# A change to a kernel

A Trainium2 kernel in raw Bass. Each change is traced through the code before it is run; then its result is given, and at the end why.

## The inputs

From the reference program:

~~~python
kernel_name = 'mk_macaron_d2_jaxref_r8_0a67de'
~~~

The reference program's inputs, by name, type and shape:

~~~text
L0_attn_hidden_states: float32 [16, 256, 256]
L0_attn_Wq: float32 [256, 1024]
L0_attn_Wk: float32 [256, 1024]
L0_attn_Wv: float32 [256, 2048]
L0_attn_Wg: float32 [256, 2048]
L0_attn_Ws: float32 [256, 1024]
L0_attn_Wo: float32 [2048, 256]
L0_attn_g_norm_weight: float32 [128]
L0_ffn_gate_w: float32 [64, 256]
L0_ffn_w_gate: float32 [64, 256, 128]
L0_ffn_w_up: float32 [64, 256, 128]
L0_ffn_w_down: float32 [64, 128, 256]
L1_attn_Wi: float32 [256, 256]
L1_attn_Wf: float32 [256, 256]
L1_attn_Wg: float32 [256, 256]
L1_attn_Wo: float32 [256, 256]
L1_attn_gnorm_w: float32 [256]
L1_ffn_lut: float32 [16]
L1_ffn_gate_idx: int32 [688, 256]
L1_ffn_up_idx: int32 [688, 256]
L1_ffn_down_idx: int32 [256, 688]
~~~

## The kernel

This version passes the check below. Parts that the changes do not touch are left out, as marked.

~~~python
from contextlib import ExitStack
import concourse.bass as bass
from concourse import mybir
F32 = mybir.dt.float32
F32R = mybir.dt.float32r
U32 = mybir.dt.uint32
I32 = mybir.dt.int32
ALU = mybir.AluOpType
ACT = mybir.ActivationFunctionType
AX = mybir.AxisListType
P = 128
D = 256
DC = D // P
B, T = 16, 256
NTOK = B * T
NTILE = NTOK // P
E, F, CAP = 64, 128, 128
H, DK, DV, M = 16, 64, 128, 64
INTER = 688
NLUT = 16
FT = -(-INTER // P)
# ... lines 22 to 24 left out
PIECE = 2048
EPS = 1e-5
ROW = D + E
class Mem:
# ... lines 29 to 31 left out
    def sb(self, name, shape, dt=F32):
        return self.ctx.enter_context(self.nc.sbuf_tensor(self.tag + name, shape, dt))
# ... lines 34 to 40 left out
    def sem(self, name):
        self.sems.append(self.ctx.enter_context(self.nc.semaphore(self.tag + name)))
        return self.sems[-1]
    def sem2(self, name):
        return [self.sem(name + "0"), self.sem(name + "1")]
# ... lines 46 to 55 left out
def constants(nc, mem):
# ... lines 57 to 68 left out
    s_set, s_cut, s_blocks, s_iota = mem.sem("c_set"), mem.sem("c_cut"), mem.sem("c_blocks"), mem.sem("c_iota")
    with nc.Block() as block:
        @block.gpsimd
        def _(pool):
# ... lines 73 to 77 left out
                                    fill=1.0, base=0, pattern=[[-1, P]], channel_multiplier=1).then_inc(s_cut, 1)
            for blk in (0, 2):
                nc.gpsimd.affine_select(out=c["causal"][:, blk, :], in_=c["causal"][:, blk, :],
                                        compare_op=ALU.is_ge, fill=0.0, base=0, pattern=[[1, P]],
                                        channel_multiplier=-1).then_inc(s_cut, 1)
            nc.gpsimd.memset(c["earlier"][:, :], 0.0).then_inc(s_blocks, 1)
            pool.wait_ge(s_blocks, 1)
            for k in range(4):
                own = slice(32 * k, 32 * k + 32)
                nc.gpsimd.memset(c["earlier"][own, own], 1.0).then_inc(s_blocks, 1)
                nc.gpsimd.iota(base_i[own, :], pattern=[[0, 1]], base=1, channel_multiplier=P).then_inc(s_iota, 1)
            pool.wait_ge(s_blocks, 5)
            pool.wait_ge(s_iota, 4)
            nc.gpsimd.iota(row_i[:, :], pattern=[[1, P]], base=0, channel_multiplier=0).then_inc(s_iota, 1)
            nc.gpsimd.iota(col_i[:, :], pattern=[[0, 1]], base=0, channel_multiplier=1).then_inc(s_iota, 1)
            nc.gpsimd.affine_select(out=c["earlier"][:, :], in_=c["earlier"][:, :], compare_op=ALU.is_ge, fill=0.0,
                                    base=-1, pattern=[[1, P]], channel_multiplier=-1).then_inc(s_cut, 1)
            pool.wait_ge(s_iota, 6)
            nc.gpsimd.tensor_copy(c["slot_row"][:, :], row_i[:, :]).then_inc(s_cut, 1)
            nc.gpsimd.tensor_copy(c["slot_col"][:, :], col_i[:, :]).then_inc(s_cut, 1)
            nc.gpsimd.tensor_copy(c["tile_base"][:, :], base_i[:, :]).then_inc(s_cut, 1)
            pool.wait_ge(s_cut, 7)
            nc.gpsimd.tensor_scalar(c["slot_half"][:, :], c["slot_col"][:, :], 0.5, None, ALU.add).then_inc(s_cut, 1)
# ... lines 101 to 107 stand in the diff
    R = 4
    EARLY = 6
    NG = E // 4
    NB = 6
    TRIPLES = (range(0, 3), range(3, 6), range(6, 8), range(8, 11), range(11, 14), range(14, 16))
    with ExitStack() as ctx:
# ... lines 114 to 120 stand in the diff
        mv = mem.sb("mv", [P, 2, 4, 2])
        ve = mem.sb("ve", [P, 2, 4])
        mean = mem.sb("mean", [P, 2, 4])
        rstd = mem.sb("rstd", [P, 2, 4])
        shift = mem.sb("shift", [P, 2, 4])
        lnT = mem.sb("lnT", [P, 2, DC, 2 * P])
        lg = mem.sb("lg", [P, 2, 2, 2, E])
        mx = mem.sb("mx", [P, 2, 4, 8])
        nm = mem.sb("nm", [P, 2, 4])
        left = mem.sb("left", [P, 2, 2, E])
        chosen = mem.sb("chosen", [P, 2, 2, E])
        ex = mem.sb("ex", [P, 2, 2, 2, E])
        den = mem.sb("den", [P, 2, 4])
        rden = mem.sb("rden", [P, 2, 4])
        cum = mem.sb("cum", [P, HALF * P])
        local = mem.sb("local", [P, NG, P + 2])
        reached = mem.sb("reached", [P, NG, CAP])
        holds = mem.sb("holds", [P, NG, CAP])
        passed = mem.sb("passed", [P, NG])
        under = mem.sb("under", [P, 2, 3, P])
        signs = mem.sb("signs", [P, 2, 3, P])
        count = mem.sb("count", [P, E])
        tbase = mem.sb("tbase", [P, E])
        fill = mem.sb("fill", [P, E])
        tok = mem.sb("tok", [P, E])
        bank = [mem.ps(f"bank{k}", [P, 512]) for k in range(NB)]
        psT = [bank[u].rearrange("p (c t) -> p c t", c=DC) for u in range(2)]
        psL = [bank[2 + u][:, 0:2 * E].rearrange("p (h e) -> p h e", h=2) for u in range(2)]
        psM = [bank[4 + u][:, 0:P] for u in range(2)]
        psG = mem.ps("psG", [P, DC, E])
        gw_here, gw_turned, gw_ready = mem.sem("gw_here"), mem.sem("gw_turned"), mem.sem("gw_ready")
        zero_set, zero_out = mem.sem("zero_set"), mem.sem("zero_out")
        x_here, x_kept, row_out = ([mem.sem(f"{n}{k}") for k in range(R)] for n in ("x_here", "x_kept", "row_out"))
        stats, moments, shifted, rstd_ok, shift_ok = (mem.sem(n) for n in ("stats", "moments", "shifted", "rstd_ok", "shift_ok"))
# ... lines 155 to 162 stand in the diff
        by_half = counts.rearrange("(e h r) -> h e r", h=2, r=HALF * P)
        by_tile = counts.rearrange("(g f h r t) -> f h r g t", f=4, h=2, r=HALF, t=P)
        def picked_bank(k):
            first = TRIPLES[k // 4][0]
            n = len(TRIPLES[k // 4])
            return bank[k % NB][:, 0:n * (P + 1)].rearrange("p (n t) -> p n t", t=P + 1), first, n, k % 4
        def of_bank(table, k):
            ps, first, n, e4 = picked_bank(k)
            return table.rearrange("p (g f) -> p g f", f=4)[:, first:first + n, e4]
        def count_back(engine, parts, r0, r1):
            for f, h in parts:
# ... lines 174 to 182 stand in the diff
            def _(sp):
                def load(j):
# ... lines 185 to 230 stand in the diff
                    act.wait_ge(shift_ok, j + 1)
                    if j >= R:
                        act.wait_ge(row_out[j % R], 32 * (j // R))
                    for u in range(2):
                        for h in range(2):
                            nc.scalar.activation(row[:, j % R, u, h, 0:D], xt[:, j % R, u, h, :], ACT.Identity,
                                                 bias=shift[:, j % 2, 2 * u + h:2 * u + h + 1],
                                                 scale=rstd[:, j % 2, 2 * u + h:2 * u + h + 1]).then_inc(normed[u], 1)
                def turned_out(j):
                    for u in range(2):
                        act.wait_ge(turned[u], 4 * j + 4)
# ... lines 242 to 247 stand in the diff
                turned_out(0)
                normalise(1)
                for j in range(NJ):
                    if j + 1 < NJ:
                        turned_out(j + 1)
                    act.wait_ge(nm_ok, j + 1)
                    if j >= 2:
                        act.wait_ge(weights, 4 * (j - 1))
                    for u in range(2):
                        for h in range(2):
                            nc.scalar.activation(ex[:, j % 2, u, h, :], lg[:, j % 2, u, h, :], ACT.Exp,
                                                 bias=nm[:, j % 2, 2 * u + h:2 * u + h + 1],
                                                 accum_out=den[:, j % 2, 2 * u + h:2 * u + h + 1]).then_inc(exps, 1)
                    if j + 2 < NJ:
                        normalise(j + 2)
                    act.wait_ge(rden_ok, j + 1)
                    for u in range(2):
# ... lines 265 to 271 stand in the diff
                    act.wait_ge(picked[1], (k + 1) // 2)
                    if k // 2 >= 2:
                        act.wait_ge(counted[1], k // 2 - 1)
                    nc.scalar.activation(of_bank(tbase[:, :], k), ps[:, :, P], ACT.Copy)
                    for r in range(n):
                        e = 4 * (first + r) + e4
                        sign = nc.scalar.activation(signs[:, (k // 2) % 2, r, :], ps[:, r, 0:P], ACT.Sign, bias=cst["slot_half"][:, 0:1], scale=-1.0,
                                                    accum_out=count[:, e:e + 1])
# ... lines 280 to 286 stand in the diff
                    pool.wait_ge(moments, 4 * j + 4)
                    if j >= 2:
                        for u in range(2):
                            pool.wait_ge(normed[u], 2 * (j - 1))
                    nc.gpsimd.tensor_scalar(ve[:, k, :], mv[:, k, :, 1], EPS, None, ALU.add).then_inc(shifted, 1)
                    nc.gpsimd.tensor_scalar(mean[:, k, :], mv[:, k, :, 0], -1.0, None, ALU.mult).then_inc(shifted, 1)
                    pool.wait_ge(shifted, 2 * j + 2)
                    nc.gpsimd.tensor_tensor(out=rstd[:, k, :], in0=ve[:, k, :], in1=cst["minus_half"][:, 0:4],
                                            op=ALU.pow).then_inc(rstd_ok, 1)
                    pool.wait_ge(rstd_ok, j + 1)
                    nc.gpsimd.tensor_tensor(out=shift[:, k, :], in0=mean[:, k, :], in1=rstd[:, k, :],
                                            op=ALU.mult).then_inc(shift_ok, 1)
                pool.wait_ge(lo_ok, 1)
                pool.wait_ge(passed_ok, 1)
                nc.gpsimd.tensor_tensor(out=local[:, NG // 2:NG, 0:P], in0=local[:, NG // 2:NG, 0:P],
                                        in1=local[:, NG // 2:NG, P + 1].unsqueeze(2).to_broadcast([P, NG // 2, P]),
                                        op=ALU.add).then_inc(spread, 1)
            @block.vector
            def _(dve):
                def moments_of(j):
                    dve.wait_ge(x_here[j % R], 32 * (j // R) + 32)
                    if j >= 2:
                        dve.wait_ge(shift_ok, j - 1)
                    for k in range(4):
                        nc.vector.bn_stats(bs[:, j % 2, k, :], xt[:, j % R, k // 2, k % 2, :]).then_inc(stats, 1)
# ... lines 312 to 338 left out
                for j in range(NJ):
                    choose(j)
                    if j + 2 < NJ:
# ... lines 342 to 344 left out
                    for u in range(2):
                        dve.wait_ge(maskT[u], j + 1)
                        at = slice((2 * j + u) * P, (2 * j + u + 1) * P)
                        nc.vector.tensor_tensor_scan(cum[:, at], cst["causal"][:, 1, :], psM[u][:, :], 0.0,
                                                     ALU.mult, ALU.add).then_inc(keyed[u], 1)
                dve.wait_ge(lo_ps, 1)
                dve.wait_ge(base_set, 1)
                nc.vector.tensor_copy(local[:, :, P + 1], psG[:, 0, 0:NG]).then_inc(lo_ok, 1)
                dve.wait_ge(lo_ok, 1)
                nc.vector.tensor_tensor(out=passed[:, :], in0=local[:, :, P - 1], in1=local[:, :, P + 1], op=ALU.add).then_inc(passed_ok, 1)
                dve.wait_ge(passed_ok, 1)
# ... lines 356 to 368 left out
                for k in range(0, 4 * len(TRIPLES), 2):
                    ps, first, n, e4 = picked_bank(k)
                    dve.wait_ge(picked[0], k // 2 + 1)
# ... lines 372 to 390 left out
                nc.vector.tensor_tensor(out=slot_tok[:, :], in0=tok[:, :], in1=fill[:, :], op=ALU.add).then_inc(tabled, 1)
                dve.wait_ge(tabled, 1)
            @block.tensor
            def _(pe):
                def turn(j):
                    for u in range(2):
# ... lines 397 to 399 left out
                        for h in range(2):
                            for c in range(DC):
                                nc.tensor.transpose(psT[u][:, c, h * P:(h + 1) * P], row[:, j % R, u, h, c * P:(c + 1) * P],
# ... lines 403 to 414 left out
                for c in range(DC):
                    nc.tensor.transpose(psG[:, c, :], gw_in[:, c * P:(c + 1) * P], cst["ident"][0:E, 0:E]).then_inc(gw_turned, 1)
# ... lines 417 to 420 left out
                for j in range(NJ):
                    if j + 1 < NJ:
                        score(j + 1)
                    for u in range(2):
                        pe.wait_ge(chosen_ok[u], j + 1)
                        if j > 0:
                            pe.wait_ge(keyed[u], j)
                        nc.tensor.transpose(psM[u][:, :], chosen[:, u, :, :].rearrange("p h e -> p (h e)"),
                                            cst["ident"][:, :]).then_inc(maskT[u], 1)
                    if j + 2 < NJ:
                        turn(j + 2)
                pe.wait_ge(local_here, 16 * 16)
                nc.tensor.matmul(psG[:, 0, 0:NG], cst["earlier"][:, :], local[:, :, P - 1], start=True, stop=True).then_inc(lo_ps, 1)
                for u in range(2):
                    pe.wait_ge(keyed[u], NJ)
                for k in range(4 * len(TRIPLES)):
# ... lines 437 to 444 left out
                    mm.then_inc(picked[k % 2], 1)
        clear_semaphores(nc, mem)
def moe_experts(nc, cst, tag, rows, w_gate, w_up, w_down, slot_tok, stream_a, stream_b, pool_dma, run, wide=None, scales_here=None):
# ... lines 448 to 451 left out
    with ExitStack() as ctx:
        mem = Mem(nc, ctx, tag)
# ... lines 454 to 456 left out
        xg = mem.sb("xg", [P, U, ROW])
# ... lines 458 to 464 left out
        w_here = [mem.sem(f"w_here{k}") for k in range(V)]
        got, added = pool_dma
        got0, added0 = 16 * run * (E // U), 16 * run * (E // 2)
        down = mem.sem("down")
        turned, xgT_ok, hid, silued, gated, y_ok = (
            mem.sem2(n) for n in ("turned", "xgT_ok", "hid", "silued", "gated", "y_ok"))
        streams = [stream_a, stream_b]
        if wide:
            pieces = wide
            stage = mem.sb("stage", [P, 2, PIECE])
            piece_here, piece_high, piece_low = mem.sem2("piece_here"), mem.sem("piece_high"), mem.sem("piece_low")
# ... lines 476 to 480 left out
        def half_of(h):
            src, high, low, scale = pieces[h // 2]
            at = slice((h % 2) * (PIECE // 2), (h % 2 + 1) * (PIECE // 2))
            return stage[:, (h // 2) % 2, at], high[:, at], low[:, at], scale
        wgv = w_gate.rearrange("e (c p) f -> e p c f", p=P)
        wuv = w_up.rearrange("e (c p) f -> e p c f", p=P)
        with nc.Block() as block:
            @block.sync
            def _(sp):
                for e in range(E):
# ... lines 491 to 495 left out
                    sp.dma_start(wd[:, k, :], w_down[e]).then_inc(w_here[k], 16)
            @block.gpsimd
            def _(pool):
                def fetch(e):
                    if e >= U:
                        pool.wait_ge(y_ok[e % 2], (e - U) // 2 + 1)
                    pool.indirect_dma_start(out=xg[:, e % U, :], out_offset=None, in_=rows,
                                            in_offset=bass.IndirectOffsetOnAxis(ap=slot_tok[:, e:e + 1], axis=0)).then_inc(got[e % U], 16)
                def scatter(e):
# ... lines 505 to 508 left out
                    pool.indirect_dma_start(out=streams[u], out_offset=bass.IndirectOffsetOnAxis(ap=slot_tok[:, e:e + 1], axis=0),
# ... lines 510 to 512 left out
                for e in range(E):
                    if e + AHEAD < E:
                        fetch(e + AHEAD)
                    scatter(e)
                for u in range(2):
                    pool.wait_ge(added[u], added0 + 16 * (E // 2))
            @block.tensor
            def _(pe):
# ... lines 521 to 545 left out
                for e in range(E):
                    if e + 1 < E:
# ... lines 548 to 551 left out
                result(E - 1)
            @block.scalar
            def _(act):
# ... lines 555 to 572 left out
                for e in range(E):
                    u, n = e % 2, e // 2
                    if e + 1 < E:
# ... lines 576 to 587 left out
            def _(dve):
# ... lines 589 to 599 left out
                    dve.wait_ge(down, e + 1)
                    if e >= W:
                        dve.wait_ge(added[u], added0 + 16 * ((e - W) // 2 + 1))
                    nc.vector.tensor_scalar(y[:, e % W, :], psY[u][:, :], xg[:, k, D + e:D + e + 1], 0.5, ALU.mult, ALU.mult).then_inc(y_ok[u], 1)
                for e in range(E):
                    u, n = e % 2, e // 2
                    dve.wait_ge(silued[u], n + 1)
                    if e >= 2:
                        dve.wait_ge(down, e - 1)
                    nc.vector.tensor_tensor(out=hT[:, u, :], in0=psH[u][:, 1, :], in1=sil[:, u, :],
                                            op=ALU.mult).then_inc(gated[u], 1)
                    if e > 0:
                        weighted(e - 1)
                    if half_at(e) is not None:
                        low_part(half_at(e))
                weighted(E - 1)
        clear_semaphores(nc, mem)
def attention_weights(nc, mem, g_norm, lut):
    w = {"norm": mem.sb("g_norm", [P, 1]), "lut": mem.sb("lut_row", [P, NLUT]), "here": mem.sem("attention_weights")}
    with nc.Block() as block:
        @block.sync
        def _(sp):
            with nc.allow_non_contiguous_dma(reason="128 words, once"):
# ... lines 623 to 629 stand in the diff
    NH = HQ // 2
    N = QPB * B
    with ExitStack() as ctx:
        mem = Mem(nc, ctx, tag)
        xab = mem.sb("xab", [P, 2, TT, D])
        xs, ln = xab[:, 0, :, :], xab[:, 1, :, :]
        xacc = mem.sb("xacc", [P, TT, D])
        bs = mem.sb("bs", [P, TT, 6])
        mv = mem.sb("mv", [P, TT, 2])
        ve = mem.sb("ve", [P, TT])
        rstd = mem.sb("rstd", [P, TT])
        lnT = mem.sb("lnT", [P, 2, DC, T], F32R)
        qT = mem.sb("qT", [P, NH, T])
        kT = mem.sb("kT", [P, NH, T])
        em = mem.sb("em", [P, TT, HQ * M])
        emT = mem.sb("emT", [P, NH, T])
        v = mem.sb("v", [P, 2, TT, HQ * DV])
        tg = mem.sb("tg", [P, TT, HQ * DV])
        rz = mem.sb("rz", [P, NH, T])
        at = mem.sb("at", [P, HQ, 3 * P])
        bt = at
        sq = mem.sb("sq", [P, TT * HQ * DV])
        okn = sq[:, 0:NH * T].rearrange("p (a t) -> p a t", a=NH)
        ez = sq[:, NH * T:2 * NH * T].rearrange("p (s m) -> p s m", m=M)
        mxs = mem.sb("mxs", [P, TT * HQ])
        sm = mem.sb("sm", [P, TT * HQ])
        es = mem.sb("es", [P, TT * HQ])
        pzT = mem.sb("pzT", [P, NH, T])
        ss = mem.sb("ss", [P, TT * HQ])
        ms = mem.sb("ms", [P, TT * HQ])
        orstd = mem.sb("orstd", [P, TT, HQ])
        o1 = mem.sb("o1", [P, TT, HQ * DV])
        o2 = o1
        oT = mem.sb("oT", [P, 2, HQ, T], F32R)
        index = mem.sb("index", [P, 3, LCOL], I32)
        pick = mem.sb("pick", [P, 3, LCOL])
        found = mem.sb("found", [P, 3, LCOL])
        psA = [mem.ps(f"psA{k}", [P, 512]) for k in range(2)]
        psB = [mem.ps(f"psB{k}", [P, 512]) for k in range(2)]
        psC = [mem.ps(f"psC{k}", [P, 512]) for k in range(2)]
        psD = mem.ps("psD", [P, 2, 512])
        names = ("x_here x_out_done xs_ok xacc_ok stats moments shifted rstd_ok ln_ok ln_ps lnTh_ok lnTl_ok "
# ... lines 672 to 686 stand in the diff
            return a.rearrange("p a b -> p (a b)")
        with nc.Block() as block:
            @block.sync
            def _(sp):
                def load(b):
                    if b > 0:
                        sp.wait_ge(xacc_ok, b)
                        sp.wait_ge(ln_ps, b)
                    sp.dma_start(xab[:, 0, :, :], av[b]).then_inc(x_here, 16)
                    sp.dma_start(xab[:, 1, :, :], bv[b]).then_inc(x_here, 16)
                def load_index(b):
                    for k in range(3):
                        sp.dma_start(index[:, k, :], flat_rows(indices[k])[:, b * LCOL:(b + 1) * LCOL]).then_inc(index_here, 16)
                def store_looked_up(b):
                    sp.wait_ge(looked, NLUT * b + NLUT)
                    for k in range(3):
                        sp.dma_start(flat_rows(looked_up[k])[:, b * LCOL:(b + 1) * LCOL], found[:, k, :]).then_inc(looked_out, 16)
                def store(b):
                    sp.wait_ge(acc_ok, QPB * b + QPB)
                    sp.dma_start(ov[b], xacc[:, :, :]).then_inc(x_out_done, 16)
                load(0)
                load_index(0)
# ... lines 709 to 720 stand in the diff
                    pool.wait_ge(x_here, 32 * b + 32)
                    nc.gpsimd.tensor_tensor(out=xs, in0=xs, in1=xab[:, 1, :, :], op=ALU.add).then_inc(xs_ok, 1)
                def rstd_of_stream(b):
                    pool.wait_ge(moments, TT * b + TT)
                    nc.gpsimd.tensor_scalar(ve[:, :], mv[:, :, 1], EPS, None, ALU.add).then_inc(shifted, 1)
                    pool.wait_ge(shifted, b + 1)
                    nc.gpsimd.tensor_tensor(out=rstd[:, :], in0=ve[:, :], in1=cst["minus_half"][:, 0:TT], op=ALU.pow).then_inc(rstd_ok, 1)
                def accumulator(b):
                    if b > 0:
                        pool.wait_ge(x_out_done, 16 * b)
                    pool.wait_ge(xs_ok, b + 1)
                    nc.gpsimd.tensor_copy(xacc[:, :, :], xs).then_inc(xacc_ok, 1)
                def look_up(b, codes):
                    for c in codes:
                        if c == 0:
                            pool.wait_ge(index_here, 48 * b + 48)
                            if b > 0:
                                pool.wait_ge(looked_out, 48 * b)
                                pool.wait_ge(looked, NLUT * b)
                            nc.gpsimd.tensor_scalar(found[:, :, :], index[:, :, :], 0.0, w["lut"][:, 0:1],
                                                    ALU.is_equal, ALU.mult).then_inc(looked, 1)
                        else:
                            pool.wait_ge(looked, NLUT * b + c)
                            nc.gpsimd.tensor_scalar(pick[:, :, :], index[:, :, :], float(c), w["lut"][:, c:c + 1],
                                                    ALU.is_equal, ALU.mult).then_inc(picked, 1)
                            pool.wait_ge(picked, (NLUT - 1) * b + c)
                            nc.gpsimd.tensor_tensor(out=found[:, :, :], in0=found[:, :, :], in1=pick[:, :, :],
                                                    op=ALU.add).then_inc(looked, 1)
# ... lines 749 to 841 left out
            def _(dve):
# ... lines 843 to 874 left out
                def masked(n, heads, ps_ready, done):
                    for h in heads:
                        dve.wait_ge(ps_ready, HQ * n + h + 1)
                        nc.vector.tensor_tensor(out=at[:, h, :], in0=psB[h % 2][:, 0:3 * P],
# ... lines 879 to 965 left out
            def _(pe):
# ... lines 967 to 1048 left out
                def slots_read(n):
                    if n > 0:
                        pe.wait_ge(pzt_ok, n)
                    for a in range(NH):
                        pe.wait_ge(at_ok, HQ * n + 2 * a + 2)
                        for i, (t, j) in enumerate(((0, 0), (1, 0), (1, 1))):
                            for h in (2 * a, 2 * a + 1):
                                r = (h % 2) * M
                                mm = nc.tensor.matmul(psC[0][r:r + M, a * T + t * P:a * T + (t + 1) * P], em[:, j, h * M:(h + 1) * M],
                                                      at[:, h, i * P:(i + 1) * P], start=(j == 0), stop=(j == t))
# ... lines 1059 to 1148 left out
def turn_matrices(nc, tag, cst, groups):
    NB = 4
    with ExitStack() as ctx:
        mem = Mem(nc, ctx, tag)
        ps = [mem.ps(f"ps{k}", [P, 512]) for k in range(NB)]
        turned, high_ok, left_ps = mem.sem("turned"), mem.sem("high_ok"), mem.sem("left_ps")
        with nc.Block() as block:
            @block.tensor
            def _(pe):
                for k, (high, low, srcs) in enumerate(groups):
                    if k >= NB:
                        pe.wait_ge(left_ps, k - NB + 1)
                    at = 0
                    for src in srcs:
                        rows, cols = src.shape
                        mm = nc.tensor.transpose(ps[k % NB][0:cols, at:at + rows], src, cst["ident"][0:rows, 0:rows])
                        at += rows
# ... lines 1166 to 1173 left out
            def _(dve):
                split = 0
                for k, (high, low, srcs) in enumerate(groups):
# ... lines 1177 to 1180 left out
                    else:
                        split += 1
                        dve.wait_ge(high_ok, split)
                        nc.vector.tensor_tensor(out=low, in0=whole, in1=high, op=ALU.subtract).then_inc(left_ps, 1)
        clear_semaphores(nc, mem)
def ffn_groups(w_gu, w_dn, wgT, wuT, wdT):
    groups = []
    for w, dst in ((w_gu[0], wgT), (w_gu[1], wuT)):
# ... lines 1189 to 1193 left out
    for f in range(FT):
        n = P if f < FT - 1 else FLAST
        groups.append((wdT[0:n, 0, f, :], wdT[0:n, 1, f, :], [w_dn[:, c, f * P:f * P + n] for c in range(DC)]))
# ... lines 1197 to 1204 left out
def lut_ffn(nc, cst, tag, sources, x_out, wgT, wuT, wdT):
    G = 4
    NU = NTILE // G
    with ExitStack() as ctx:
        mem = Mem(nc, ctx, tag)
# ... lines 1210 to 1229 left out
        (x_here, added, res_ok, stats, moments, shifted, rstd_ok, ln_ok, ln_ps, lnT_hi, lnT_lo, gate_ps, up_ps, sil_ok,
         h_ok, h_hi, h_lo, down_ps, y_ok, y_out) = (mem.sem(n) for n in names.split())
        sv = [s[0:NTOK, :].rearrange("(m g p) d -> m p g d", g=G, p=P) for s in sources]
        yv = x_out.rearrange("(m g p) d -> m p g d", g=G, p=P)
# ... lines 1234 to 1243 left out
        with nc.Block() as block:
# ... lines 1245 to 1373 left out
            def _(pe):
# ... lines 1375 to 1381 left out
                def down(m, u):
                    pe.wait_ge(h_lo, FT * m + FT)
                    pe.wait_ge(y_ok, 2 * m)
                    for k in range(2):
                        for g in (2 * k, 2 * k + 1):
                            for f in range(FT):
                                n = rows_of(f)
                                mm = split_matmul(nc, psY[k][:, (g % 2) * D:(g % 2 + 1) * D],
                                                  [hT[0:n, u, part, f, g * P:(g + 1) * P] for part in range(2)],
                                                  [wdT[0:n, part, f, :] for part in range(2)], f == 0, f == FT - 1)
                        mm.then_inc(down_ps, 1)
                def unit(m, u, ahead, behind):
                    pe.wait_ge(lnT_lo, DC * m + DC)
                    for f in range(FT):
# ... lines 1396 to 1398 left out
                        for w, ps, ready in ((wgT, psG, gate_ps), (wuT, psU, up_ps)):
# ... lines 1400 to 1411 left out
def hgrn(nc, cst, tag, x_in, x_out, wT, norm_w):
    R = 4
    TT = T // P
    with ExitStack() as ctx:
        mem = Mem(nc, ctx, tag)
        xt = mem.sb("xt", [P, R, TT, D])
# ... lines 1418 to 1425 left out
        ti, tf, tg, ai, ag, gate, rest, val, o, osq, pT = (
            mem.sb(n, [P, DC, T]) for n in "ti tf tg ai ag gate rest val o osq pT".split())
# ... lines 1428 to 1438 left out
        I, Gt = [psI, psI2], [psG, psG2]
        names = ("nw_here nw_ok stats moments shifted rstd_ok ln_ok ln_ps lnT_ok i_ps f_ps g_ps ti_ok tf_ok tg_ok "
                 "ai_ok ag_ok gate_ok rest_ok val_ok o_ok osq_ok ss_ps ms_ok orstd_ok pT_ok y_ps y_ok y_out")
        (nw_here, nw_ok, stats, moments, shifted, rstd_ok, ln_ok, ln_ps, lnT_ok, i_ps, f_ps, g_ps, ti_ok, tf_ok,
         tg_ok, ai_ok, ag_ok, gate_ok, rest_ok, val_ok, o_ok, osq_ok, ss_ps, ms_ok, orstd_ok, pT_ok, y_ps, y_ok, y_out) = (
            mem.sem(n) for n in names.split())
        x_here = mem.sem2("x_of_parity")
        xv = x_in.rearrange("(b t p) d -> b p t d", t=TT, p=P)
        yv = x_out.rearrange("(b t p) d -> b p t d", t=TT, p=P)
        def flat(a):
            return a.rearrange("p c t -> p (c t)")
        def slots(engine, body):
            for k in range(R):
                body(k, k, True, True)
            with engine.Fori(1, B // R - 1) as i:
                for k in range(R):
                    body(R * i + k, k, True, True)
            for k in range(R):
                body(B - R + k, k, k < R - 1, k < R - 2)
        with nc.Block() as block:
            @block.sync
            def _(sp):
                def load(b, k):
                    sp.dma_start(xt[:, k, :, :], xv[b]).then_inc(x_here[k % 2], 16)
                def slot(b, k, ahead, ahead2):
                    if ahead2:
# ... lines 1465 to 1468 left out
                        load(b + 2, (k + 2) % R)
# ... lines 1470 to 1528 left out
            def _(dve):
# ... lines 1530 to 1543 left out
                def slot(b, k, ahead, ahead2):
# ... lines 1545 to 1562 left out
                    if ahead2:
                        moments_of(b + 2, (k + 2) % R)
                    dve.wait_ge(ss_ps, b + 1)
                    nc.vector.tensor_scalar(ms[:, :], psS, 1.0 / D, EPS, ALU.mult, ALU.add).then_inc(ms_ok, 1)
                    if ahead2:
                        normalise(b + 2, (k + 2) % R)
# ... lines 1569 to 1602 left out
                    pe.wait_ge(osq_ok, b + 1)
                    pe.wait_ge(ms_ok, b)
                    for t in range(TT):
                        for c in range(DC):
                            mm = nc.tensor.matmul(psS[:, t:t + 1], osq[:, c, t * P:(t + 1) * P], cst["causal"][:, 1, 0:1],
                                                  start=(c == 0), stop=(c == DC - 1))
                    mm.then_inc(ss_ps, 1)
                    pe.wait_ge(pT_ok, DC * b + DC)
                    pe.wait_ge(y_ok, 2 * b)
                    for t in range(TT):
                        for c in range(DC):
                            mm = nc.tensor.matmul(psY[:, t * D:(t + 1) * D], pT[:, c, t * P:(t + 1) * P], wT[:, 3, c, :],
                                                  start=(c == 0), stop=(c == DC - 1))
                    mm.then_inc(y_ps, 1)
                    if ahead2:
                        turn(b + 2)
                turn(0)
                project(0, 0)
                turn(1)
                slots(pe, slot)
        clear_semaphores(nc, mem)
def macaron(nc, x, Wq, Wk, Wv, Wg, Ws, Wo, g_norm, gate_w, w_gate, w_up, w_down,
            Wi1, Wf1, Wg1, Wo1, gnorm1, lut, gate_idx, up_idx, down_idx, out):
# ... lines 1626 to 1632 stand in the diff
    looked_up = [nc.dram_tensor(f"looked_up{k}", idx.shape, F32, kind="Internal").ap()
                 for k, idx in enumerate((gate_idx, up_idx, down_idx))]
    with ExitStack() as ctx:
        mem = Mem(nc, ctx)
        slot_tok = mem.sb("slot_tok", [P, E], U32)
        pool_dma = [mem.sem(f"got{k}") for k in range(8)], mem.sem2("added")
        cst = constants(nc, mem)
# ... lines 1640 to 1646 stand in the diff
            for name, src in (("q", Wq), ("k", Wk), ("s", Ws), ("v", Wv), ("g", Wg), ("o", Wo)):
                src = src.rearrange("(h v) d -> v h d", v=DV) if name == "o" else src.rearrange("(c p) n -> p c n", p=P)
                cut = wide[name][0].shape[1] // PIECE
                rows_each = src.shape[1] // cut
                for r in range(cut):
                    at = slice(r * PIECE, (r + 1) * PIECE)
                    pieces.append((src[:, r * rows_each:(r + 1) * rows_each, :], wide[name][0][:, at], wide[name][1][:, at],
                                   w["norm"][:, 0:1] if name == "o" else None))
# ... lines 1655 to 1664 stand in the diff
        wuT = mem.sb("wuT", [P, 2, DC, INTER], F32R)
        wdT = mem.sb("wdT", [P, 2, FT, D], F32R)
        h_raw = mem.sb("h_raw", [P, 4, DC, D])
        h_T = mem.sb("h_T", [P, 4, DC, D])
        h_here = mem.sem("h_here")
        with nc.Block() as block:
            @block.sync
            def _(sp):
                for k, src in enumerate((Wi1, Wf1, Wg1, Wo1)):
                    sp.dma_start(h_raw[:, k, :, :], src.rearrange("(r p) n -> p r n", p=P)).then_inc(h_here, 16)
                for k in range(2):
                    sp.dma_start(w_gu[k][:, 0:FT - 1, :], looked_up[k][0:(FT - 1) * P, :].rearrange("(f p) d -> p f d", p=P)).then_inc(h_here, 16)
                    sp.dma_start(w_gu[k][0:FLAST, FT - 1, :], looked_up[k][(FT - 1) * P:INTER, :]).then_inc(h_here, 16)
# ... lines 1678 to 1684 stand in the diff
        'L0_attn_g_norm_weight', 'L0_ffn_gate_w', 'L0_ffn_w_gate', 'L0_ffn_w_up', 'L0_ffn_w_down',
        'L1_attn_Wi', 'L1_attn_Wf', 'L1_attn_Wg', 'L1_attn_Wo', 'L1_attn_gnorm_w',
        'L1_ffn_lut', 'L1_ffn_gate_idx', 'L1_ffn_up_idx', 'L1_ffn_down_idx']
def kernel(**inputs):
    import numpy as _np
    import concourse.bacc as _bacc
    from concourse import mybir as _mybir
    from concourse.bass_utils import run_bass_kernel_spmd as _run
    nc = _bacc.Bacc("TRN2", target_bir_lowering=False, num_devices=1)
    arrays, args = {}, []
    for name in _INS:
        a = _np.ascontiguousarray(inputs[name])
        if name == 'L0_attn_hidden_states':
            a = a.reshape(NTOK, D)
        arrays[f"in_{name}"] = a
        args.append(nc.dram_tensor(f"in_{name}", a.shape, _mybir.dt.from_np(a.dtype), kind="ExternalInput").ap())
    out = nc.dram_tensor("out_stream", (NTOK, D), _mybir.dt.float32, kind="ExternalOutput").ap()
    macaron(nc, *args, out)
    r = _run(nc, [arrays], core_ids=[0])
    return r.results[0]["out_stream"].reshape(B, T, D)
~~~

## The check

Each version is built for the chip and then run in the instruction-level simulator with its race detector on. The run must end, and the outputs must be finite and agree with the reference within bounds. A version can fail by a data race, a semaphore race, a deadlock, NaN or inf, wrong values, a read of memory that it has not written, or a refusal by the build. The simulator fills memory that was never written with NaN and refuses most reads of bytes that still belong to an earlier tile. The race detector takes semaphore waits and drains, with what follows from them, as order. Queue order serves between TensorE's matmuls and transposes, except in the row-tile case below; on another engine it does not order a compute instruction's write after an earlier compute instruction's read, whatever the distance. It also counts as data races, when nothing orders them, two engines on one PSUM bank and 32-partition quadrant, reads included; two matmuls from different row tiles of one tiling mode into one bank and quadrant; and two Pool instructions in which different Q7 cores both read or both write the same 16 partitions, the cores being counted from each operand's start partition. A wait on an engine's compute instruction covers its earlier compute instructions. Most reads of SBUF or PSUM bytes last written under another tensor's name are refused, padding included.

## Change 1, to the kernel above

~~~diff
--- before.py
+++ after.py
@@ -101,7 +101,7 @@
             nc.gpsimd.tensor_scalar(c["slot_pad"][:, :], c["slot_col"][:, :], float(NTOK - P + 1), None, ALU.add).then_inc(s_cut, 1)
             pool.wait_ge(s_cut, 9)
     return c
-def moe_router(nc, cst, tag, x_src, gate_w, rows, stream_a, stream_b, slot_tok, counts):
+def moe_router(nc, cst, tag, x_src, gate_w, rows, fresh, slot_tok, counts):
     HALF = NTILE // 2
     NZ = 11
     NJ = HALF // 2
@@ -114,7 +114,7 @@
         mem = Mem(nc, ctx, tag)
         gw_in = mem.sb("gw_in", [E, D])
         gwT = mem.sb("gwT", [P, DC, E])
-        zeros = mem.sb("zeros", [P, (NTOK // P + 1) * D // NZ])
+        zeros = mem.sb("zeros", [P, (NTOK // P + 1) * D // NZ]) if fresh else None
         xt = mem.sb("xt", [P, R, 2, 2, D])
         row = mem.sb("row", [P, R, 2, 2, ROW])
         bs = mem.sb("bs", [P, 2, 4, 6])
@@ -155,8 +155,9 @@
         normed, turned, lnT_ok, logits, lg_ok = (mem.sem2(n) for n in ("normed", "turned", "lnT_ok", "logits", "lg_ok"))
         top, nm_ok, exps, rden_ok, weights = (mem.sem(n) for n in ("top", "nm_ok", "exps", "rden_ok", "weights"))
         cut, chosen_ok, maskT, keyed = (mem.sem2(n) for n in ("cut", "chosen_ok", "maskT", "keyed"))
-        cum_out, local_here, base_set, lo_ps, lo_ok, passed_ok = (
-            mem.sem(n) for n in ("cum_out", "local_here", "base_set", "lo_ps", "lo_ok", "passed_ok"))
+        local_here, base_set, lo_ps, lo_ok, passed_ok = (
+            mem.sem(n) for n in ("local_here", "base_set", "lo_ps", "lo_ok", "passed_ok"))
+        cum_out = mem.sem2("cum_out")
         spread, reached_ok, holds_ok = (mem.sem(n) for n in ("spread", "reached_ok", "holds_ok"))
         picked, counted = (mem.sem2(n) for n in ("picked", "counted"))
         halved, filled, tokened, tabled = (mem.sem(n) for n in ("halved", "filled", "tokened", "tabled"))
@@ -174,9 +175,11 @@
                 at = 32 * f + HALF * h
                 engine.dma_start(local[at + r0:at + r1, :, 0:P], by_tile[f, h, r0:r1]).then_inc(local_here, 16)
         xv = x_src.rearrange("(h j p) d -> j p h d", h=2, p=P)
-        av = stream_a[0:NTOK, :].rearrange("(h j p) d -> j p h d", h=2, p=P)
         rv = rows[0:NTOK, :].rearrange("(h j p) d -> j p h d", h=2, p=P)
-        zv = stream_b.rearrange("(p k r) d -> p k (r d)", p=P, k=NZ)
+        if fresh:
+            stream_a, stream_b = fresh
+            av = stream_a[0:NTOK, :].rearrange("(h j p) d -> j p h d", h=2, p=P)
+            zv = stream_b.rearrange("(p k r) d -> p k (r d)", p=P, k=NZ)
         QUARTERS = [(f, h) for f in range(4) for h in range(2)]
         with nc.Block() as block:
             @block.sync
@@ -185,46 +188,48 @@
                     if j >= R:
                         for u in range(2):
                             sp.wait_ge(normed[u], 2 * (j - R) + 2)
-                        sp.wait_ge(x_kept[j % R], 32 * (j // R))
+                        if fresh:
+                            sp.wait_ge(x_kept[j % R], 32 * (j // R))
                     for u in range(2):
                         sp.dma_start(xt[:, j % R, u, :, :], xv[2 * j + u]).then_inc(x_here[j % R], 16)
                 def keep(j):
                     sp.wait_ge(x_here[j % R], 32 * (j // R) + 32)
                     for u in range(2):
                         sp.dma_start(av[2 * j + u], xt[:, j % R, u, :, :]).then_inc(x_kept[j % R], 16)
-                def counts_out(r0, r1):
+                def rows_written(j):
+                    sp.wait_ge(weights, 4 * j + 4)
                     for u in range(2):
-                        sp.wait_ge(keyed[u], r1 // 2)
-                    for h in range(2):
-                        sp.dma_start(by_half[h][:, r0 * P:r1 * P], cum[h * E:(h + 1) * E, r0 * P:r1 * P]).then_inc(cum_out, 16)
+                        sp.dma_start(rv[2 * j + u], row[:, j % R, u, :, :]).then_inc(row_out[j % R], 16)
                 load(0)
                 sp.dma_start(gw_in[:, :], gate_w).then_inc(gw_here, 16)
                 for j in range(1, R):
                     load(j)
-                sp.wait_ge(zero_set, 1)
-                sp.dma_start(stream_a[NTOK:NTOK + P, :], zeros[:, 0:D]).then_inc(zero_out, 16)
-                sp.dma_start(rows[NTOK:NTOK + P, :], zeros[:, 0:ROW]).then_inc(zero_out, 16)
-                for j in range(NJ):
-                    keep(j)
-                    for k in range(NZ * j // NJ, NZ * (j + 1) // NJ):
+                if fresh:
+                    sp.wait_ge(zero_set, 1)
+                    sp.dma_start(stream_a[NTOK:NTOK + P, :], zeros[:, 0:D]).then_inc(zero_out, 16)
+                    sp.dma_start(rows[NTOK:NTOK + P, :], zeros[:, 0:ROW]).then_inc(zero_out, 16)
+                    for k in range(NZ):
                         sp.dma_start(zv[:, k, :], zeros[:, :]).then_inc(zero_out, 16)
-                    sp.wait_ge(weights, 4 * j + 4)
-                    for u in range(2):
-                        sp.dma_start(rv[2 * j + u], row[:, j % R, u, :, :]).then_inc(row_out[j % R], 16)
+                for j in range(NJ - 1):
+                    if fresh and j < NJ - R:
+                        keep(j)
+                    rows_written(j)
                     if j + R < NJ:
                         load(j + R)
-                    if j == EARLY - 1:
-                        counts_out(0, 2 * EARLY)
                     if j == EARLY:
-                        sp.wait_ge(cum_out, 32)
+                        sp.wait_ge(cum_out[0], 32)
                         count_back(sp, QUARTERS, 0, 2 * EARLY)
-                counts_out(2 * EARLY, HALF)
-                sp.wait_ge(cum_out, 64)
+                rows_written(NJ - 1)
+                sp.wait_ge(cum_out[1], 32)
                 count_back(sp, QUARTERS[0:4], 2 * EARLY, HALF)
+                if fresh:
+                    for j in range(NJ - R, NJ):
+                        keep(j)
+                    for k in range(R):
+                        sp.wait_ge(x_kept[k], 32 * (NJ // R))
+                    sp.wait_ge(zero_out, 16 * NZ + 32)
                 for k in range(R):
-                    sp.wait_ge(x_kept[k], 32 * (NJ // R))
                     sp.wait_ge(row_out[k], 32 * (NJ // R))
-                sp.wait_ge(zero_out, 16 * NZ + 32)
             @block.scalar
             def _(act):
                 def normalise(j):
@@ -242,6 +247,11 @@
                         if j > 0:
                             act.wait_ge(logits[u], 2 * j)
                         nc.scalar.activation(lnT[:, u, :, :], psT[u][:, :, :], ACT.Copy).then_inc(lnT_ok[u], 1)
+                def counts_out(r0, r1):
+                    for u in range(2):
+                        act.wait_ge(keyed[u], r1 // 2)
+                    for h in range(2):
+                        act.dma_start(by_half[h][:, r0 * P:r1 * P], cum[h * E:(h + 1) * E, r0 * P:r1 * P]).then_inc(cum_out[r0 > 0], 16)
                 act.wait_ge(gw_turned, DC)
                 nc.scalar.activation(gwT[:, :, :], psG[:, :, :], ACT.Copy).then_inc(gw_ready, 1)
                 normalise(0)
@@ -265,7 +275,10 @@
                         for h in range(2):
                             nc.scalar.activation(row[:, j % R, u, h, D:ROW], ex[:, j % 2, u, h, :], ACT.Copy,
                                                  scale=rden[:, j % 2, 2 * u + h:2 * u + h + 1]).then_inc(weights, 1)
-                act.wait_ge(cum_out, 64)
+                    if j == EARLY:
+                        counts_out(0, 2 * EARLY)
+                counts_out(2 * EARLY, HALF)
+                act.wait_ge(cum_out[1], 32)
                 count_back(act, QUARTERS[4:8], 2 * EARLY, HALF)
                 for k in range(1, 4 * len(TRIPLES), 2):
                     ps, first, n, e4 = picked_bank(k)
@@ -280,7 +293,8 @@
                     sign.then_inc(counted[1], 1)
             @block.gpsimd
             def _(pool):
-                nc.gpsimd.memset(zeros[:, :], 0.0).then_inc(zero_set, 1)
+                if fresh:
+                    nc.gpsimd.memset(zeros[:, :], 0.0).then_inc(zero_set, 1)
                 nc.gpsimd.tensor_copy(local[:, :, P], cst["tile_base"][:, 0:1].to_broadcast([P, NG])).then_inc(base_set, 1)
                 for j in range(NJ):
                     k = j % 2
@@ -623,7 +637,7 @@
                 sp.dma_start(w["norm"][:, :], g_norm.rearrange("(v o) -> v o", o=1)).then_inc(w["here"], 16)
             sp.dma_start(w["lut"][:, :], lut.partition_broadcast(P)).then_inc(w["here"], 16)
     return w
-def attention(nc, cst, w, tag, stream_a, stream_b, x_out, indices, looked_up):
+def attention(nc, cst, w, tag, stream_a, stream_b, x_out, second, zero_row, indices, looked_up):
     HQ = 4
     QPB = H // HQ
     TT = T // P
@@ -672,15 +686,15 @@
                  "v_ps v_ok q_ps q_ok k_ps k_ok g_ps th_ok tg_ok s_ps sc_ok em_ok scan_ok rz_ok et_ps et_ok "
                  "at_ps at_ok ok_ps okn_ok okb_ps mx_ok sub_ok pe_ok sm_ok es_ok ezt_ps pzt_ok bt_ps bt_ok "
                  "ov_ps sq_ok ss_ok ms_ok orstd_ok o1_ok o2_ok ot_ps oth_ok otl_ok out_ps acc_ok "
-                 "index_here picked looked looked_out")
+                 "index_here picked looked looked_out zeroed")
         (x_here, x_out_done, xs_ok, xacc_ok, stats, moments, shifted, rstd_ok, ln_ok, ln_ps, lnTh_ok, lnTl_ok,
          v_ps, v_ok, q_ps, q_ok, k_ps, k_ok, g_ps, th_ok, tg_ok, s_ps, sc_ok, em_ok, scan_ok, rz_ok, et_ps, et_ok,
          at_ps, at_ok, ok_ps, okn_ok, okb_ps, mx_ok, sub_ok, pe_ok, sm_ok, es_ok, ezt_ps, pzt_ok, bt_ps, bt_ok,
          ov_ps, sq_ok, ss_ok, ms_ok, orstd_ok, o1_ok, o2_ok, ot_ps, oth_ok, otl_ok, out_ps, acc_ok,
-         index_here, picked, looked, looked_out) = (mem.sem(n) for n in names.split())
+         index_here, picked, looked, looked_out, zeroed) = (mem.sem(n) for n in names.split())
         av = stream_a[0:NTOK, :].rearrange("(b t p) d -> b p t d", t=TT, p=P)
         bv = stream_b[0:NTOK, :].rearrange("(b t p) d -> b p t d", t=TT, p=P)
-        ov = x_out.rearrange("(b t p) d -> b p t d", t=TT, p=P)
+        ov = x_out[0:NTOK, :].rearrange("(b t p) d -> b p t d", t=TT, p=P)
         def over_slots(stat):
             return stat[:, :].unsqueeze(2).to_broadcast([P, TT * HQ, M])
         def flat(a):
@@ -709,12 +723,18 @@
                 for b in range(B):
                     if b + 1 < B:
                         load(b + 1)
+                    for t in range(TT):
+                        at = (TT * b + t) * P
+                        sp.dma_start(second[at:at + P, :], zero_row).then_inc(zeroed, 16)
                     store_looked_up(b)
                     if b + 1 < B:
                         load_index(b + 1)
                     store(b)
+                for pad in (second, x_out):
+                    sp.dma_start(pad[NTOK:NTOK + P, :], zero_row).then_inc(zeroed, 16)
                 sp.wait_ge(x_out_done, 16 * B)
                 sp.wait_ge(looked_out, 48 * B)
+                sp.wait_ge(zeroed, 16 * (NTILE + 2))
             @block.gpsimd
             def _(pool):
                 def add_stream(b):
@@ -1626,7 +1646,8 @@
     rows = nc.dram_tensor("rows", [NTOK + P, ROW], F32, kind="Internal").ap()
     stream_a = nc.dram_tensor("stream_a", [NTOK + P, D], F32, kind="Internal").ap()
     stream_b = nc.dram_tensor("stream_b", [NTOK + P, D], F32, kind="Internal").ap()
-    x_att = nc.dram_tensor("x_att", [NTOK, D], F32, kind="Internal").ap()
+    x_att = nc.dram_tensor("x_att", [NTOK + P, D], F32, kind="Internal").ap()
+    stream_c = nc.dram_tensor("stream_c", [NTOK + P, D], F32, kind="Internal").ap()
     x_ffn = nc.dram_tensor("x_ffn", [NTOK, D], F32, kind="Internal").ap()
     x_hgrn = nc.dram_tensor("x_hgrn", [NTOK, D], F32, kind="Internal").ap()
     counts = nc.dram_tensor("counts", [E * NTOK], F32, kind="Internal").ap()
@@ -1640,7 +1661,7 @@
         with ExitStack() as inner:
             wmem = Mem(nc, inner)
             w = attention_weights(nc, wmem, g_norm, lut)
-            moe_router(nc, cst, "r1_", x, gate_w, rows, stream_a, stream_b, slot_tok, counts)
+            moe_router(nc, cst, "r1_", x, gate_w, rows, (stream_a, stream_b), slot_tok, counts)
             wide = {name: [wmem.sb(f"w{name}_{part}", [P, cols], F32R) for part in ("high", "low")]
                     for name, cols in (("q", PIECE), ("k", PIECE), ("s", PIECE), ("v", WIDE), ("g", WIDE), ("o", WIDE))}
             pieces = []
@@ -1655,10 +1676,10 @@
             moe_experts(nc, cst, "e1_", rows, w_gate, w_up, w_down, slot_tok, stream_a, stream_b, pool_dma, 0, pieces, w["here"])
             for name in wide:
                 w[name] = [part[:, :].rearrange("p (c n) -> p c n", c=H if name == "o" else DC) for part in wide[name]]
-            attention(nc, cst, w, "a_", stream_a, stream_b, x_att, (gate_idx, up_idx, down_idx), looked_up)
+            attention(nc, cst, w, "a_", stream_a, stream_b, x_att, stream_c, rows[NTOK:NTOK + P, 0:D], (gate_idx, up_idx, down_idx), looked_up)
             clear_semaphores(nc, wmem)
-        moe_router(nc, cst, "r2_", x_att, gate_w, rows, stream_a, stream_b, slot_tok, counts)
-        moe_experts(nc, cst, "e2_", rows, w_gate, w_up, w_down, slot_tok, stream_a, stream_b, pool_dma, 1)
+        moe_router(nc, cst, "r2_", x_att[0:NTOK, :], gate_w, rows, None, slot_tok, counts)
+        moe_experts(nc, cst, "e2_", rows, w_gate, w_up, w_down, slot_tok, x_att, stream_c, pool_dma, 1)
         w_gu = [mem.sb(f"w_gu{k}", [P, FT, D]) for k in range(2)]
         w_dn = mem.sb("w_down", [P, DC, INTER])
         wgT = mem.sb("wgT", [P, 2, DC, INTER], F32R)
@@ -1678,7 +1699,7 @@
                 sp.dma_start(w_dn[:, :, :], looked_up[2].rearrange("(c p) o -> p c o", p=P)).then_inc(h_here, 16)
                 sp.wait_ge(h_here, 16 * 9)
         turn_matrices(nc, "t_", cst, ffn_groups(w_gu, w_dn, wgT, wuT, wdT) + hgrn_groups(h_raw, h_T))
-        lut_ffn(nc, cst, "f1_", [stream_a, stream_b], x_ffn, wgT, wuT, wdT)
+        lut_ffn(nc, cst, "f1_", [x_att, stream_c], x_ffn, wgT, wuT, wdT)
         hgrn(nc, cst, "h_", x_ffn, x_hgrn, h_T, gnorm1)
         lut_ffn(nc, cst, "f2_", [x_hgrn], out, wgT, wuT, wdT)
 _INS = ['L0_attn_hidden_states', 'L0_attn_Wq', 'L0_attn_Wk', 'L0_attn_Wv', 'L0_attn_Wg', 'L0_attn_Ws', 'L0_attn_Wo',
~~~

### Trace

1. Hunks in order.
- Signature: `moe_router` takes `fresh` in place of two streams.
- `zeros` is allocated only if fresh.
- `cum_out` becomes a pair of semaphores.
- `av` and `zv` are built only if fresh.
- SP program: `x_kept` waits guarded, `counts_out` removed, `rows_written` added, all zero DMAs moved to the front, `keep(4..7)` moved to the end.
- ACT: gains `counts_out`, called inside the loop at `j == EARLY` and after the loop.
- Pool: the `zeros` memset is guarded.
- `attention`: new `second`, `zero_row` and semaphore `zeroed`, 32+2 new DRAM-to-DRAM DMAs, and `ov` sliced to NTOK rows.
- `macaron`: `x_att` grows by P rows, `stream_c` is new, and r2, e2 and f1 are rewired to them.

2. Constants: NTILE = 32, HALF = 16, NJ = 8, R = 4, EARLY = 6, NZ = 11. `zeros` is 33*256//11 = 768 wide, which covers 0:D = 256 and 0:ROW = 320.

3. Names when `fresh` is None. Does any printed line touch an unbound `av`, `zv`, `stream_a` or a None `zeros`? `keep` uses `av`, but both of its calls sit under `if fresh` or `if fresh and j < NJ - R`. The zero DMAs, the memset and the `zero_out` wait are under `if fresh` too. Lines 312 to 338 and 356 to 420 are partly left out; they are DVE and PE programs, and the diff does not touch them.

4. xt slots on SP, fresh. Trip j=0: `keep(0)` waits x_here[0] >= 32 and issues two stores, x_kept[0] reaching 32. `rows_written(0)` follows, then `load(4)` waits normed[u] >= 2 and x_kept[0] >= 32*(4//4) = 32. Trip 3: keep(3), then load(7) waits x_kept[3] >= 32. Trips 4 to 6 load nothing, since j+R < 8 fails. Afterwards `keep(4)` waits x_here[0] >= 64; load(4) brought that to 64. Final waits x_kept[k] >= 64: four DMAs per slot give 64. Can a later keep fill the 32 of an earlier wait? keep(4) is issued after load(4) has waited, so no.

5. xt, not fresh. Load(4) overwrites slot 0 with only normed[u] >= 2 as guard. Readers of slot 0 are DVE's `bn_stats` and ACT's normalise; the DMA reader is gone. Both h activations of each u bump normed[u], so 2 covers all ACT reads. ACT waited `shift_ok, j + 1`, which follows Pool's `moments` wait of 4*j+4. The lines between stats and moments are unseen, but moments come from the finished bn_stats outputs. The guard covers the DVE readers through that chain.

6. Rows. `rows_written(j)` waits weights >= 4j+4 and adds 32 to row_out[j%R]. ACT's normalise(4), made at ACT trip j=2, waits row_out[0] >= 32, which SP supplies at trip 0 after weights >= 4. ACT produces those at its trip 0. Normalise(7), at ACT trip 5, needs rows_written(3), which needs weights >= 16 from ACT trip 3. The last is rows_written(7) after the loop. Final row_out[k] is 64, matching 32*(8//4). Before that, SP issues 13 zero DMAs after `zero_set`, which is Pool's very first instruction. Nothing cycles.

7. Deadlock around the moved counts DMA. ACT at j=6, after its weights for trip 6, waits keyed[u] >= 6, that is scans 0 to 5. DVE's scan 5 stands before choose(6) in DVE order and waits maskT[u] >= 6. PE's trip 5 does score(6), then waits chosen_ok >= 6 and keyed >= 5. Score(6) needs lnT from `turned_out(6)`, which ACT issued at trip 5. ACT trip 6 work needs rden_ok >= 7, which by the printed order comes after a choose that follows scan 5. So ACT's wait needs nothing ACT does later. The second call waits keyed >= 8, after all ACT loop trips; scan 7 needs chosen and maskT of trip 7, whose ACT inputs are already issued. The hidden parts of choose were not moved by the diff.

8. SP at trip 6 waits `cum_out[0]` >= 32. ACT issues it after weights 28, the same value SP just waited on. Nothing ACT needs up to there comes from SP later than trip 3. SP then runs rows_written(7) and waits `cum_out[1]` >= 32, issued by ACT alone.

9. Order and data of the counts. `cum_out[r0 > 0]`: r0=0 selects index 0, r0=12 selects index 1. Each gets two DMAs of 16, so 32 is the full total, the form the Trainium skill's DMA page demands. Early readback covers tiles r 0:12 of each half and waits the first; late readback covers 12:16 and waits the second, on SP and on ACT alike. Does the ACT readback lose something by not waiting for the early counts? It reads only r 12 to 16 of `counts`, written by the late DMAs, and writes other `local` partitions, so no. local_here totals 8 early + 4 + 4 late = 16 DMAs, matching `16 * 16`. cum columns 0:1536 are read while DVE writes columns of tile 12 upward: disjoint.

10. Semaphore pairs at clearing: cum_out[0] is waited in full by SP, cum_out[1] by both, zero_out at 16*11+32 = 208 for 13 DMAs. Unused x_kept and zero_out simply stay at 0 in r2.

11. Attention zeroing. b runs 0..15, t 0..1, at = (2b+t)*128, last 31*128 = 3968, ending at 4096. `zero_row` is `rows[NTOK:NTOK+P, 0:D]`, 128 by 256, the shape of each destination. Who writes it? r1 stores `zeros[:, 0:ROW]` there and waits zero_out before its block ends; e1 only gathers from rows. The two pads add two DMAs: 34 in all, matching `16 * (NTILE + 2)`. No DMA destination overlaps: `ov` stores cover rows below 4096, the pad is above. SP gains no wait before the final one, so no other queue is held up.

12. r2 and e2. r2 no longer rezeros the rows pad; does anything dirty it? `rv` covers rows[0:NTOK] and nothing scatters to rows, so the pad keeps its zeros, gate columns included. The product in `weighted` is thus zero for empty slots. Scatters accumulate into x_att and stream_c: both have NTOK+P rows, data rows from `ov` or zero_row, pads from zero_row. Attention's final waits cover all of these. Formerly the base was a copy of x_att plus zeros, so the sums agree. Could e2's accumulate meet r2's reads of x_att? r2's loads are all consumed through x_here before its block ends.

13. f1 reads `s[0:NTOK, :]` of x_att and stream_c; e2's Pool waits added[u] to the full count before its block ends. `x_out[0:NTOK]` keeps the attention store shape, and `x_att[0:NTOK, :]` gives r2 its 4096 rows for the rearrange.

14. Weighing. No fault was met. The riskiest access is e2's accumulation into x_att and stream_c with their pads, closed by `sp.wait_ge(zeroed, 16 * (NTILE + 2))` together with the x_out_done wait; next is ACT's mid-loop wait on keyed, closed by scan 5 preceding choose(6) on DVE. The forecast is that the version passes, with the left-out choose and scatter lines as the remaining doubt.

Verdict before the run: it passes the check (chance of passing: 88 in 100).

### Result

The version passed the check. It also gave the right result on a Trainium2 chip.

## Why change 1 passed

A near version failed with a semaphore race:

~~~text
SemaphoreRace: Activation (I-416) increments semaphore 160:r1_cum_out from 32 to 48 and is not ordered after SP (I-193)'s wait for it >= 32, which can be met by Activation (I-401) (incremented it to 16), Activation (I-402) (incremented it to 32) and also by Activation (I-402) (incremented it to 32) and this update: on hardware the wait may pass after either.
~~~

From that version to this one:

~~~diff
--- before.py
+++ after.py
@@ -156,6 +156,7 @@
         top, nm_ok, exps, rden_ok, weights = (mem.sem(n) for n in ("top", "nm_ok", "exps", "rden_ok", "weights"))
         cut, chosen_ok, maskT, keyed = (mem.sem2(n) for n in ("cut", "chosen_ok", "maskT", "keyed"))
-        cum_out, local_here, base_set, lo_ps, lo_ok, passed_ok = (
-            mem.sem(n) for n in ("cum_out", "local_here", "base_set", "lo_ps", "lo_ok", "passed_ok"))
+        local_here, base_set, lo_ps, lo_ok, passed_ok = (
+            mem.sem(n) for n in ("local_here", "base_set", "lo_ps", "lo_ok", "passed_ok"))
+        cum_out = mem.sem2("cum_out")
         spread, reached_ok, holds_ok = (mem.sem(n) for n in ("spread", "reached_ok", "holds_ok"))
         picked, counted = (mem.sem2(n) for n in ("picked", "counted"))
@@ -217,8 +218,8 @@
                         load(j + R)
                     if j == EARLY:
-                        sp.wait_ge(cum_out, 32)
+                        sp.wait_ge(cum_out[0], 32)
                         count_back(sp, QUARTERS, 0, 2 * EARLY)
                 rows_written(NJ - 1)
-                sp.wait_ge(cum_out, 64)
+                sp.wait_ge(cum_out[1], 32)
                 count_back(sp, QUARTERS[0:4], 2 * EARLY, HALF)
                 if fresh:
@@ -251,5 +252,5 @@
                         act.wait_ge(keyed[u], r1 // 2)
                     for h in range(2):
-                        act.dma_start(by_half[h][:, r0 * P:r1 * P], cum[h * E:(h + 1) * E, r0 * P:r1 * P]).then_inc(cum_out, 16)
+                        act.dma_start(by_half[h][:, r0 * P:r1 * P], cum[h * E:(h + 1) * E, r0 * P:r1 * P]).then_inc(cum_out[r0 > 0], 16)
                 act.wait_ge(gw_turned, DC)
                 nc.scalar.activation(gwT[:, :, :], psG[:, :, :], ACT.Copy).then_inc(gw_ready, 1)
@@ -278,5 +279,5 @@
                         counts_out(0, 2 * EARLY)
                 counts_out(2 * EARLY, HALF)
-                act.wait_ge(cum_out, 64)
+                act.wait_ge(cum_out[1], 32)
                 count_back(act, QUARTERS[4:8], 2 * EARLY, HALF)
                 for k in range(1, 4 * len(TRIPLES), 2):
~~~

The weakest place is the hand-over of the count stores. The change moves `counts_out` from SP to ACT, while SP still waits for the first two DMAs before its early `count_back`. When SP itself issued all four, its own earlier wait for 32 stood in its queue before the later increments. With ACT issuing, nothing makes ACT's second call follow SP's wait or the completion of the first call's stores.

The line that keeps it right is `.then_inc(cum_out[r0 > 0], 16)` with `cum_out = mem.sem2("cum_out")`: the first call (r0 = 0) raises only `cum_out[0]` to 32, the second (r0 = 12) only `cum_out[1]` to 32. Each wait for 32 needs both increments of its own semaphore, and no later increment exists.

The near version kept one `cum_out`. Its message shows I-401 and I-402 raising it to 16 and 32, and I-416 raising it from 32 to 48 with no order after SP's wait I-193 for 32; I-416 is likely the first store of the second call. The rule comes from the message, and the DMA page supports it: increments of a later DMA in flight can fill an earlier wait's count, so that wait proves nothing about the earlier data.

The trace in hindsight. The forecast was right. Step 9 decided it: `cum_out[r0 > 0]` gives each semaphore two DMAs of 16, so 32 is its full total. It did not ask what one shared semaphore would do, though its count closes that risk. Step 4 asked that very question for `x_kept` and closed it soundly: SP issues both the wait and keep(4).

Recounted: 13 zero DMAs give 208, `local_here` 16 DMAs, `zeroed` 34, and x_kept and row_out 64 per slot.

Steps 5, 7 and 12 rested partly on left-out lines (moments, choose, the scatter); the pass settles those doubts for the checker, and the chip run gave the right result too.

To carry over. When DMAs that raise a semaphore move to another queue than the one that waits on a partial count, check that later increments are ordered after that wait or after the increments it counts, or that each batch has its own semaphore whose full total the wait names.
